# A change to a kernel

A Trainium2 kernel in raw Bass. Each change is traced through the code before it is run; then its result is given, and at the end why.

## The inputs

From the reference program:

~~~python
kernel_name = 'mk_prb_d1_jaxref_r8_eb7d6d'
~~~

The reference program's inputs, by name, type and shape:

~~~text
L0_attn_x: float32 [4, 1024, 128]
L0_attn_norm_g: float32 [128]
L0_attn_norm_b: float32 [128]
L0_attn_qw: float32 [128, 128]
L0_attn_kw: float32 [128, 128]
L0_attn_vw: float32 [128, 128]
L0_attn_ow: float32 [128, 128]
L0_attn_ob: float32 [128]
L0_attn_ffn_norm_g: float32 [128]
L0_attn_ffn_norm_b: float32 [128]
L0_attn_w1: float32 [256, 128]
L0_attn_b1: float32 [256]
L0_attn_w2: float32 [128, 256]
L0_attn_b2: float32 [128]
L0_ffn_wqkv: float32 [2, 128, 1536]
L0_ffn_q_scale: float32 [2, 64]
L0_ffn_k_scale: float32 [2, 64]
L0_ffn_wo: float32 [2, 512, 128]
L0_ffn_ln_g: float32 [2, 128]
L0_ffn_ln_b: float32 [2, 128]
L0_ffn_w1: float32 [2, 128, 682]
L0_ffn_b1: float32 [2, 682]
L0_ffn_w2: float32 [2, 341, 128]
L0_ffn_b2: float32 [2, 128]
~~~

## The kernel

This version passes the check below. Parts that the changes do not touch are left out, as marked.

~~~python
from contextlib import ExitStack
import concourse.bass as bass
import numpy as np
from concourse import mybir
F32 = mybir.dt.float32
BF16 = mybir.dt.bfloat16
ALU = mybir.AluOpType
ACT = mybir.ActivationFunctionType
AX = mybir.AxisListType
P = 128
NB = 4
T = 1024
NT = T // P
D = 128
# ... lines 15 to 18 left out
DEPTH = 2
H, DH = 8, 64
INNER = H * DH
WIN = 64
HID = int(D * 4 * 2 / 3)
CHUNKS = [(0, 128), (128, 128), (256, HID - 256)]
NC = len(CHUNKS)
EPS = 1e-5
MASKED = -1e30
C_ID, C_GRP, C_GQ, C_GK, C_BD, C_VM, C_CAUSAL = 0, 128, 256, 384, 512, 640, 768
# ... lines 29 to 31 left out
MASK_END = 3 * P + WIN
def constants():
# ... lines 34 to 52 left out
    half = np.arange(0, DH, 2, dtype=f)
# ... lines 54 to 63 left out
    tab = np.stack([cos * sc * f(8), cos / sc, sin * sc * f(8), sin / sc], 1).astype(f)
    tab = tab.reshape(NT, P, 4, DH).transpose(1, 0, 2, 3)
    own = (i[:WIN, None] >= i[None, :WIN])
    before = (i[:WIN, None] <= i[None, :WIN])
# ... lines 68 to 73 left out
    return cst, np.ascontiguousarray(tab), np.ascontiguousarray(mask)
def need(eng, sem, value):
    if isinstance(value, int) and value <= 0:
        return
    eng.wait_ge(sem, value)
def program(nc, a, out):
    with ExitStack() as ctx:
        def sb(name, shape, dt=F32):
            return ctx.enter_context(nc.sbuf_tensor(name, shape, dt))
        def sem(name):
            return ctx.enter_context(nc.semaphore(name))
        cst = sb("cst", [P, C_END])
        ident = cst[:, C_ID:C_ID + P]
# ... lines 87 to 91 left out
        value_mask = cst[:, C_VM:C_VM + BL].rearrange("p (h d) -> p h d", h=NG)
        place_mask = cst[:, C_HM:C_HM + NG]
        group_mask = cst[:, C_GM:C_GM + NG]
        state_decay = cst[:, C_SD:C_SD + 1]
        hidden = sb("hidden", [P, NC * NB * P])
# ... lines 97 to 103 stand in the diff
        wqkv = sb("wqkv", [P, DEPTH, 3 * INNER])
        wo = sb("wo", [P, DEPTH, 4, D])
        w1 = sb("w1", [P, DEPTH, 2 * HID])
        w2 = sb("w2", [P, DEPTH, NC, D])
        b1c = sb("b1c", [P, DEPTH, 2, NC])
        b1e = sb("b1e", [P, DEPTH, 2, NC])
        col = sb("col", [P, 16])
        COLS = {"ng": 0, "nb": 1, "ob": 2, "fg": 3, "fb": 4, "b1a": 5, "b2a": 7,
                "lg": 8, "lb": 10, "b2": 12, "b2sum": 14}
        def c(name, k=0):
            return col[:, COLS[name] + k:COLS[name] + k + 1]
        aT = sb("aT", [P, 8, P])
        x = sb("x", [P, NB, NT, D])
        x1T = x[:, :, :, :].rearrange("p b t d -> p b (t d)")
        xnT = sb("xnT", [P, NB, 1 + T])
        x2T = sb("x2T", [P, NB, 1 + T])
        mv = sb("mv", [P, NT, NB, 2])
        vpe = sb("vpe", [P, NT, NB])
        rstd = sb("rstd", [P, NT, NB])
        cbst = [sb("cbst0", [P, NB, 2, 6]), sb("cbst1", [P, NB, NT, 6])]
        xst = cbst[1]
# ... lines 125 to 130 left out
        gsh = [sb(f"gsh{k}", [P, NB]) for k in range(2)]
        hT = sb("hT", [P, NB, P])
        sq = sb("sq", [P, 2 * INNER])
        ss = sb("ss", [P, 2, 2 * H])
        rn = sb("rn", [P, 2, 2 * H])
# ... lines 136 to 142 stand in the diff
        vmix = [sb(f"vmix{b}", [P, H, DH + 1]) for b in range(NB)]
# ... lines 144 to 149 stand in the diff
        xr = sb("xr", [P, NB, 1 + P])
        lmv = sb("lmv", [P, NB, 2])
        lbst = sb("lbst", [P, NB, 6])
        lvar = sb("lvar", [P, NB])
        lrs = sb("lrs", [P, NB])
        hn = sb("hn", [P, NB, D])
# ... lines 156 to 158 left out
        hf = hidden[:, :].rearrange("p (k n) -> p k n", k=NC)
# ... lines 160 to 166 left out
        araw = pr[:, :, :, :].rearrange("p u h n -> p (u h) n")[:, 0:8, :]
        state = sb("state", [P, NB, BL])
        vx = sb("vx", [P, 2, NBL, P])
        kx = hidden[:, 0:2 * INNER].rearrange("p (u c j n) -> p u c j n", u=2, c=NBL, j=NG)
        qx = prT[:, :, :].rearrange("p h n -> p (h n)").rearrange("p (u c g n) -> p u c g n", u=2, c=NBL, g=NG)
        sm = m1[:, 0, :].rearrange("p (u c g n) -> p u c g n", u=2, c=NBL, g=NG)
        before = sb("before", [P, NB, NBL, BL])
        ayT = gg[:, 0, :]
        afh = avm[:, :, :, :].rearrange("p u c n -> p u (c n)")
        value_weights = aT[:, 2, :].rearrange("p (g h d) -> p g h d", g=NG, h=NG)
        fin = aqk[:, :, :, :].rearrange("p u g n -> p (u g) n")
        xs = sb("xs", [P, NB, D])
        osb = aqkT[:, :, :, :].rearrange("p u g n -> p (u g) n")
        pQK = ctx.enter_context(nc.psum_tensor("pQK", [P, 1024], F32))
        pV = ctx.enter_context(nc.psum_tensor("pV", [P, 512], F32))
        pT = ctx.enter_context(nc.psum_tensor("pT", [P, 1024], F32))
# ... lines 183 to 194 stand in the diff
        xst_done, st_done, var_done, rstd_done, xn_done, xnt_mm, xnt_ev, cs_done = (
            sem(n) for n in ("xst_done", "st_done", "var_done", "rstd_done", "xn_done", "xnt_mm", "xnt_ev", "cs_done"))
        awt_mm, awt_ev, be_mm, be_done, w1g_done, rope_done = (
            sem(n) for n in ("awt_mm", "awt_ev", "be_mm", "be_done", "w1g_done", "rope_done"))
        gn = [{n: sem(f"gn{k}_{n}") for n in ("agg", "dve", "mm", "var", "rs", "done")} for k in range(2)]
        LS = {n: sem(n) for n in (
            "carried", "v_kept", "h_ready", "qk_mm", "v_mm", "sq_done", "ss_done", "mul_done", "max_ss", "rn_done", "add_done",
            "qkn_done", "t_mm", "t_ev", "v_ev", "s_mm", "mx_done", "sub_done", "exp_done",
# ... lines 203 to 205 left out
        A = {n: sem(f"a_{n}") for n in (
            "xa", "qkv_mm", "sqq", "v", "floor", "rs", "qk", "t_mm", "t_ev", "vx_mm", "vx", "kx", "qx", "st_mm", "sm",
            "kv_mm", "kvm", "y_mm", "yt", "faded", "state", "ow_mm", "x1", "cs")}
        G = {n: sem(f"g_{n}") for n in ("xa", "w1_mm", "silu", "blend", "fin_mm", "xs", "osb", "out")}
        x_steps = a["L0_attn_x"].rearrange("b (t p) d -> t p b d", p=P)
        out_steps = out.rearrange("b (t p) d -> t p b d", p=P)
        block = ctx.enter_context(nc.Block())
        def need_apart(eng, sem, value):
# ... lines 214 to 220 stand in the diff
        def step_count(step):
            return NT * step[0] + step[1]
        def count(step, b):
            return NB * step_count(step) + b
        def is_first(step):
            return isinstance(step[1], int) and step[1] == 0
        def block_tile(ff):
            if ff == (0, NT - 1):
                return 0
            return ff[1] + 1 if ff and ff[0] == 1 and ff[1] + 1 < NT else None
        def is_start(step):
            return step[0] == 0 and is_first(step)
# ... lines 233 to 235 left out
        def run_bodies(eng, body):
            body((0, 0), None, None)
            body((0, 1), (0, 0), None)
            for t in range(2, NT):
                body((0, t), (0, t - 1), (0, t - 2))
            body((1, 0), (0, NT - 1), (0, NT - 2))
            body((1, 1), (1, 0), (0, NT - 1))
            for t in range(2, NT):
# ... lines 244 to 257 stand in the diff
                sp.dma_start(w2[:, l, 0:2, :], a["L0_ffn_w2"][l, 0:2 * P, :].rearrange("(c p) d -> p c d", p=P)).then_inc(w_ld, 16)
                sp.dma_start(w2[0:CHUNKS[2][1], l, 2, :], a["L0_ffn_w2"][l, 2 * P:HID, :]).then_inc(w_ld, 16)
            sp.dma_start(xs[:, :, :], x_steps[0]).then_inc(G["xs"], 16)
            sp.wait_ge(G["osb"], 1)
            sp.dma_start(out_steps[0], osb[:, :, :]).then_inc(G["out"], 16)
            with sp.Fori(1, NT) as t:
                sp.wait_ge(G["out"], 16 * t)
                sp.dma_start(xs[:, :, :], x_steps[t]).then_inc(G["xs"], 16)
                sp.wait_ge(G["osb"], t + 1)
                sp.dma_start(out_steps[t], osb[:, :, :]).then_inc(G["out"], 16)
            sp.wait_ge(G["out"], 16 * NT)
        def pool_slot(eng, new, old, ff, k):
            S = LS
            if old and k == 0 and not is_start(old):
# ... lines 272 to 276 left out
            if k == 0 and ff and ff[0] == 1:
# ... lines 278 to 280 left out
                eng.tensor_tensor(xr[:, :, 1:1 + P], xr[:, :, 1:1 + P], x1T[:, :, bass.ds(ff[1] * P, P)],
# ... lines 282 to 305 left out
        def pool_add(eng, n, k):
            S = LS
            eng.wait_ge(S["mul_done"], 2 * n + 2)
            eng.tensor_tensor(m1[:, k % 2, :], m1[:, k % 2, :], m2[:, :], ALU.add).then_inc(S["add_done"], 1)
        def pool_scale(eng, n, k):
# ... lines 311 to 314 left out
            eng.tensor_tensor(qkn[:, k % 2, :].rearrange("p (h d) -> p h d", d=DH),
                              m1[:, k % 2, :].rearrange("p (h d) -> p h d", d=DH),
                              rn[:, k % 2, :].unsqueeze(2).broadcast_to([P, 2 * H, DH]),
                              ALU.mult).then_inc(S["qkn_done"], 1)
# ... lines 319 to 338 left out
        def pool_state(eng, t):
            eng.wait_ge(A["y_mm"], 4 * t + 4)
            eng.tensor_tensor(state[:, :, :], state[:, :, :], state_decay.unsqueeze(2).broadcast_to([P, NB, BL]),
                              ALU.mult).then_inc(A["faded"], 1)
            eng.wait_ge(A["faded"], t + 1)
            eng.tensor_tensor(state[:, :, :], state[:, :, :], before[:, :, NBL - 1, :], ALU.add).then_inc(A["state"], 1)
        def pool_mask_qk(eng, t, b):
# ... lines 346 to 349 left out
            eng.tensor_tensor(kx[:, b % 2, :, :, :],
                              aqkT[:, b % 2, 1, :].rearrange("p (c n) -> p c n", c=NBL).unsqueeze(2).broadcast_to(shape),
                              place_mask.unsqueeze(1).unsqueeze(3).broadcast_to(shape), ALU.mult).then_inc(A["kx"], 1)
            need(eng, A["y_mm"], n - 1)
            eng.tensor_tensor(qx[:, b % 2, :, :, :],
                              aqkT[:, b % 2, 0, :].rearrange("p (c n) -> p c n", c=NBL).unsqueeze(2).broadcast_to(shape),
                              group_mask.unsqueeze(1).unsqueeze(3).broadcast_to(shape), ALU.mult).then_inc(A["qx"], 1)
        def pool_group_norm(eng, k):
            g = gn[k]
            eng.wait_ge(g["var"], 1)
            eng.tensor_tensor(grs[:, :], gtmp[:, 0, :], half_neg[:, 0:NB], ALU.pow).then_inc(g["rs"], 1)
        @block.gpsimd
        def _(eng):
# ... lines 363 to 366 left out
            eng.memset(xnT[:, :, 0:1], 0.0).then_inc(memset_done, 1)
            eng.memset(x2T[:, :, 0:1], 0.0).then_inc(memset_done, 1)
            for b in range(NB):
                eng.memset(kT[b][:, :, P:P + WIN], 0.0).then_inc(memset_done, 1)
                eng.memset(vmix[b][:, :, 0:DH], 0.0).then_inc(memset_done, 1)
                eng.memset(vown[b][:, :, DH:DH + 1], 1.0).then_inc(memset_done, 1)
# ... lines 373 to 401 stand in the diff
                if new and new[0] == 0:
                    pool_retention(eng, new[1], old)
            run_bodies(eng, body)
        def act_load_table(eng, function):
            place = (ACT.Gelu, ACT.Silu, ACT.Exp).index(function)
            eng.activation(warm[:, place:place + 1], half_neg[:, 0:1], function)
        def act_shift(eng, step, b):
            src = xnT if step[0] == 0 else x2T
            need(eng, LS["qk_mm"], count(step, b) - 3)
            for rows, back in ((slice(0, 64), 0), (slice(64, P), 1)):
                eng.activation(hT[rows, b, :], src[rows, b, bass.ds(step[1] * P + 1 - back, P)],
                               ACT.Copy).then_inc(LS["h_ready"], 1)
        def act_slot(eng, new, old, ff, k):
            S = LS
            if new:
                n = count(new, k)
                if k == 0:
# ... lines 419 to 427 stand in the diff
                step, b, m = turned
                eng.wait_ge(S["t_mm"], 2 * m + 1)
                if not is_start(step):
                    eng.wait_ge(S["carried"], m - 3)
                eng.activation(kT[b][:, :, 0:P], pT[:, 512:1024].rearrange("p (c n) -> p c n", c=4), ACT.Copy).then_inc(S["t_ev"], 1)
                eng.wait_ge(S["t_mm"], 2 * m + 2)
                eng.activation(qT[:, :, :], pT[:, 0:512].rearrange("p (c n) -> p c n", c=4), ACT.Copy).then_inc(S["t_ev"], 1)
            if new:
                if not is_start(new):
                    need(eng, S["o_mm"], n - 3)
                    eng.activation(vmix[k][64:P, :, 0:DH], vown[k][64:P, :, 0:DH], ACT.Copy).then_inc(S["v_kept"], 1)
                    eng.activation(kT[k][:, :, P:P + WIN], kT[k][:, :, WIN:P], ACT.Copy).then_inc(S["carried"], 1)
# ... lines 440 to 442 left out
                if not is_start(new):
                    eng.wait_ge(S["v_kept"], n - 3)
                values = pV[:, :].rearrange("p (h d) -> p h d", h=H)
                eng.activation(vown[k][:, :, 0:DH], values, ACT.Copy).then_inc(S["v_ev"], 1)
                eng.activation(vmix[k][0:64, :, 0:DH], values[0:64], ACT.Copy).then_inc(S["v_ev"], 1)
# ... lines 448 to 451 left out
            if weighted:
                eng.wait_ge(S["pt_mm"], weighted[2] + 1)
                eng.activation(prT[:, :, :], pT[:, :].rearrange("p (h n) -> p h n", h=H), ACT.Copy).then_inc(S["pt_ev"], 1)
            if k > 0:
                act_output(eng, old, k)
            if ff and k == 0:
# ... lines 458 to 463 stand in the diff
            if k == 0 and ff:
                act_load_table(eng, ACT.Gelu)
                act_gelu(eng, ff, 0)
            if new:
                eng.wait_ge(S["qk_mm"], n + 1)
                need(eng, S["ss_done"], n)
                eng.activation(sq[:, :], pQK[:, :], ACT.Square).then_inc(S["sq_done"], 1)
            if k == 0:
# ... lines 472 to 479 left out
                elif ff and old:
# ... lines 481 to 488 left out
        def act_retention_in(eng, t):
            need_apart(eng, A["vx_mm"], 4 * t)
            for b in range(NB):
                eng.activation(xa[:, b, :], xnT[:, b, bass.ds(t * P + 1, P)], ACT.Identity, bias=gsh[0][:, b:b + 1],
                               scale=gsc[0][:, b:b + 1]).then_inc(A["xa"], 1)
        def act_shift_residual(eng, step):
# ... lines 495 to 497 left out
            eng.activation(hs[0:64, :, :], xr[0:64, :, 1:1 + P], ACT.Copy).then_inc(S["hs"], 1)
            eng.activation(hs[64:P, :, :], xr[64:P, :, 0:P], ACT.Copy).then_inc(S["hs"], 1)
        def act_exp(eng, b, n):
            eng.wait_ge(LS["sub_done"], n + 1)
            eng.activation(pr[:, b % 2, :, :], pr[:, b % 2, :, :], ACT.Exp).then_inc(LS["exp_done"], 1)
        def act_output(eng, step, b):
            if step:
                eng.wait_ge(LS["ot_mm"], count(step, b) + 1)
                bank = pV if b == 0 else pM
                eng.activation(oT[:, :, :], bank[:, :].rearrange("p (c n) -> p c n", c=4), ACT.Copy).then_inc(LS["ot_ev"], 1)
# ... lines 508 to 537 left out
        def act_retention(eng, t, old):
            for k in range(NB):
                n = 4 * t + k
                eng.wait_ge(A["t_mm"], n + 1)
                need(eng, A["qx"], n - 1)
                eng.activation(aqkT[:, k % 2, :, :], pM[:, 0:256].rearrange("p (g n) -> p g n", g=2),
                               ACT.Copy).then_inc(A["t_ev"], 1)
# ... lines 545 to 552 left out
            eng.activation(ayT, pY, ACT.Copy).then_inc(A["yt"], 1)
        def act_block_in(eng, t):
            eng.wait_ge(gn[1]["done"], 1)
            need(eng, G["w1_mm"], 2 * t)
            for b in range(NB):
                eng.activation(xa[:, b, :], x1T[:, b, bass.ds(t * P, P)], ACT.Identity, bias=gsh[1][:, b:b + 1],
                               scale=gsc[1][:, b:b + 1]).then_inc(G["xa"], 1)
        def act_block_ffn(eng, t):
            for j in range(2):
                eng.wait_ge(G["w1_mm"], 2 * t + j + 1)
                eng.activation(afh[:, j, :], pQK[:, j * 512:(j + 1) * 512], ACT.Silu, bias=c("b1a", j)).then_inc(G["silu"], 1)
# ... lines 564 to 606 stand in the diff
                    act_slot(eng, new, old, ff, k)
                if new and new[0] == 0:
                    act_retention(eng, new[1], old)
            run_bodies(eng, body)
        def dve_rotate(eng, step, k, weighted, ff=None, normed=None):
# ... lines 612 to 614 left out
            cos = rope[l][:, t, 0:2, :].unsqueeze(2).broadcast_to([P, 2, H, DH])
            sin = rope[l][:, t, 2:4, :].rearrange("p g (s d) -> p g s d", s=2).unsqueeze(2).broadcast_to([P, 2, H, 2, 32])
            def turn(m, src, by, shape, **sizes):
                eng.tensor_tensor(m.rearrange(shape, g=2, h=H, **sizes), src, by, ALU.mult).then_inc(S["mul_done"], 1)
            def turn_cos():
                need(eng, S["add_done"], n - 1)
                need(eng, S["qkn_done"], n - 1)
                turn(m1[:, k % 2, :], qk, cos, "p (g h d) -> p g h d", d=DH)
            def turn_sin():
                need(eng, S["add_done"], n)
                turn(m2[:, :], rot, sin, "p (g h s d) -> p g h s d", s=2, d=32)
            def sum_squares():
                need(eng, S["max_ss"], n - 1)
                eng.tensor_reduce(ss[:, k % 2, :], sq[:, :].rearrange("p (h d) -> p h d", d=DH), AX.X,
# ... lines 629 to 653 left out
        def dve_scores(eng, b, n):
# ... lines 655 to 659 left out
            eng.tensor_tensor(pr[:, b % 2, :, :], sc, mx[:, :].unsqueeze(2).broadcast_to([P, H, P]),
                              ALU.subtract).then_inc(S["sub_done"], 1)
        def dve_output(eng, n):
# ... lines 663 to 665 left out
            eng.reciprocal(rec[:, :, :], po[:, :, :, DH]).then_inc(S["rec_done"], 1)
            eng.wait_ge(S["rec_done"], n + 1)
            eng.tensor_tensor(o[:, :].rearrange("p (c g d) -> p g c d", g=2, d=DH), po[:, :, :, 0:DH],
                              rec[:, :, :].unsqueeze(3).broadcast_to([P, 2, 4, DH]), ALU.mult).then_inc(S["o_done"], 1)
# ... lines 670 to 711 left out
        def dve_ln(eng, step):
            S, ct = LS, step_count(step)
            eng.wait_ge(S["ln_mm"], ct + 1)
            for b in range(NB):
                eng.bn_stats(lbst[:, b, :], pM[:, b * D:(b + 1) * D]).then_inc(S["ln_bst"], 1)
# ... lines 717 to 719 left out
        def dve_ln_apply(eng, step):
            S, ct = LS, step_count(step)
            eng.wait_ge(S["ln_rs"], ct + 1)
            for b in range(NB):
                eng.tensor_scalar(hn[:, b, :], pM[:, b * D:(b + 1) * D], lmv[:, b, 0:1], lrs[:, b:b + 1],
                                  ALU.subtract, ALU.mult).then_inc(S["hn_done"], 1)
        def dve_hidden(eng, step, k):
# ... lines 727 to 729 left out
            eng.scalar_tensor_tensor(out=hf[0:m, k, :], in0=pag[0:m, 0:512], scalar=b1e[0:m, l, 0, k:k + 1],
                                     in1=gg[0:m, k % 2, :], op0=ALU.add, op1=ALU.mult).then_inc(S["hf_done"], 1)
# ... lines 732 to 740 left out
        def dve_retention_qk(eng, t, b):
# ... lines 742 to 745 left out
            for g, dec in enumerate((decay_q, decay_k)):
                eng.scalar_tensor_tensor(out=aqk[:, b % 2, g, :], in0=qkv_banks[b % 2][:, g * P:(g + 1) * P],
                                         scalar=ars[:, b % 2, g:g + 1], in1=dec, op0=ALU.mult,
                                         op1=ALU.mult).then_inc(A["qk"], 1)
        def dve_retention(eng, t, old):
            eng.wait_ge(LS["qkn_done"], 4 * t + 3)
            for k in range(NB + 1):
                if k > 0:
                    dve_block_scores(eng, t, k - 1)
                if k < NB:
# ... lines 756 to 758 left out
                    eng.tensor_tensor(before[:, k, :, :], pS[:, 0:P].rearrange("p (c n) -> p c n", c=NBL),
                                      same_head, ALU.mult).then_inc(A["kvm"], 1)
# ... lines 761 to 764 left out
        def dve_block_scores(eng, t, b):
# ... lines 766 to 768 left out
            eng.tensor_tensor(sm[:, b % 2, :, :, :],
                              score_bank(b).rearrange("p (c g n) -> p c g n", c=NBL, g=NG),
                              causal.unsqueeze(1).unsqueeze(1).broadcast_to([P, NBL, NG, BL]),
                              ALU.mult).then_inc(A["sm"], 1)
        def dve_retention_out(eng, t):
# ... lines 774 to 778 left out
            for b in range(NB):
                eng.bn_stats(cbst[1][:, b, t, :], x1T[:, b, bass.ds(t * P, P)]).then_inc(A["cs"], 1)
# ... lines 781 to 785 left out
        def dve_group_norm(eng, k, gain_col, bias_col):
            dve_group_stats(eng, k)
            dve_group_spread(eng, k)
            dve_group_scale(eng, k, gain_col, bias_col)
        def group_step(eng, k, value, ins):
            ins.then_inc(gn[k]["dve"], 1)
            eng.wait_ge(gn[k]["dve"], value)
        def dve_group_stats(eng, k):
            for b in range(NB):
                eng.bn_aggr(cmv[:, b, :], cbst[k][:, b, :, :]).then_inc(gn[k]["agg"], 1)
            eng.wait_ge(gn[k]["agg"], NB)
            group_step(eng, k, 1, eng.tensor_copy(cst2[:, 0, :], cmv[:, :, 0]))
            group_step(eng, k, 2, eng.tensor_tensor(cst2[:, 1, :], cmv[:, :, 0], cmv[:, :, 0], ALU.mult))
            group_step(eng, k, 3, eng.tensor_tensor(cst2[:, 1, :], cst2[:, 1, :], cmv[:, :, 1], ALU.add))
        def dve_group_spread(eng, k):
            g = gn[k]
            eng.wait_ge(g["mm"], 1)
            group_step(eng, k, 4, eng.tensor_copy(gst[:, :, :], (pM, pV)[k][:, 0:2 * NB].rearrange("p (s b) -> p s b", s=2)))
            group_step(eng, k, 5, eng.tensor_tensor(gtmp[:, 1, :], gst[:, 0, :], gst[:, 0, :], ALU.mult))
            group_step(eng, k, 6, eng.tensor_tensor(gtmp[:, 0, :], gst[:, 1, :], gtmp[:, 1, :], ALU.subtract))
            eng.tensor_scalar(gtmp[:, 0, :], gtmp[:, 0, :], EPS, None, ALU.add).then_inc(g["var"], 1)
        def dve_group_scale(eng, k, gain_col, bias_col):
            g = gn[k]
            eng.wait_ge(g["rs"], 1)
            group_step(eng, k, 7, eng.tensor_scalar(gsc[k][:, :], grs[:, :], gain_col, None, ALU.mult))
            group_step(eng, k, 8, eng.tensor_tensor(gtmp[:, 1, :], gst[:, 0, :], gsc[k][:, :], ALU.mult))
            eng.tensor_scalar(gsh[k][:, :], gtmp[:, 1, :], -1.0, bias_col, ALU.mult, ALU.add).then_inc(g["done"], 1)
# ... lines 813 to 850 stand in the diff
                eng.tensor_tensor(c("b2sum"), c("b2", 1), c("b2a"), ALU.add).then_inc(be_done, 1)
                eng.wait_ge(be_mm, 1)
                pb = pM[:, 0:2 * DEPTH * NC].rearrange("p (l s k) -> p l s k", l=DEPTH, s=2)
                last = HID - 256
                eng.tensor_tensor(b1e[:, :, :, 0:2], pb[:, :, :, 0:2], b1c[:, :, :, 0:2], ALU.add).then_inc(be_done, 1)
                eng.tensor_tensor(b1e[0:last, :, :, 2], pb[0:last, :, :, 2], b1c[0:last, :, :, 2], ALU.add).then_inc(be_done, 1)
            def gain_into_ffn():
                for l in range(DEPTH):
                    eng.tensor_scalar(w1[:, l, :], w1[:, l, :], c("lg", l), None, ALU.mult).then_inc(w1g_done, 1)
# ... lines 860 to 870 stand in the diff
                    if new == (1, 0) and k == NB - 1:
                        dve_group_spread(eng, 1)
                    if new == (1, 1) and k == 0:
                        dve_group_scale(eng, 1, c("fg"), c("fb"))
                    dve_slot(eng, new, old, ff, k)
                    if k == 2 and new and is_start(new):
# ... lines 877 to 880 left out
        def pe_turn(eng, b, n):
            S = LS
            eng.wait_ge(S["qkn_done"], n + 1)
            need(eng, S["t_ev"], 2 * n)
            need(eng, S["pt_ev"], n - 1)
            for half in (1, 0):
                for j in range(4 * half, 4 * half + 4):
                    mm = eng.transpose(pT[:, j * P:(j + 1) * P], qkn[:, b % 2, j * P:(j + 1) * P], ident)
                mm.then_inc(S["t_mm"], 1)
        def pe_scores(eng, step, b, n):
            S = LS
            evicted, subtracted, weighed = (counted(eng, v) for v in (2 * n + 2, n, n - 1))
            eng.wait_ge(mask_done, 1)
# ... lines 894 to 896 left out
            if b == 2:
                eng.wait_ge(A["x1"], step[1] + 1 if step[0] == 0 else NT)
# ... lines 899 to 942 left out
        def pe_turn_output(eng, n, bank=pM):
# ... lines 944 to 949 left out
        def pe_wo(eng, l, n, bank=pM):
# ... lines 951 to 954 left out
        def pe_slot(eng, new, old, ff, k):
# ... lines 956 to 964 left out
            if new:
# ... lines 966 to 970 left out
                if new == (1, 0) and k == NB - 1:
                    eng.wait_ge(gn[1]["dve"], 4)
                eng.matmul(pV[:, :], hT[:, k, :], wqkv[:, l, 1024:1536], start=True, stop=True).then_inc(S["v_mm"], 1)
            if block is not None:
                need(eng, S["mul_done"], 2 * n if new else 0)
                eng.wait_ge(G["xa"], 4 * block + 4)
                for j in range(2):
                    eng.matmul(pQK[:, j * 512:(j + 1) * 512], aT[:, 4 + j, :], xa[:, :, :], start=True,
# ... lines 979 to 983 left out
            if k == 0 and ff:
                ct = step_count(ff)
                eng.wait_ge(S["hn_done"], NB * ct + NB)
                for b in range(NB):
                    mm = eng.transpose(pM[:, b * P:(b + 1) * P], hn[:, b, :], ident)
                mm.then_inc(S["hnt_mm"], 1)
            if k > 0 and old:
                if k == 1 and ff:
                    eng.wait_ge(S["x2_done"], step_count(ff) + 1)
                if k == 2 and block_ffn:
# ... lines 994 to 999 stand in the diff
                pe_group_norm(eng, 1)
            if new:
                need(eng, S["mul_done"], 2 * n)
                if block is not None:
# ... lines 1004 to 1011 left out
            if k == 0:
                if ff:
                    pe_hidden(eng, ff, (0, 1), turned, weighted)
                if old:
                    if new:
                        eng.wait_ge(S["v_ev"], 2 * n + 2)
                    pe_turn_output(eng, count(old, 0), pV)
# ... lines 1019 to 1029 left out
            if k == 1 and block_ffn:
                eng.wait_ge(S["x2_done"], NT + ff[1] + 1)
# ... lines 1032 to 1120 left out
        def pe_block_output(eng, t, b):
# ... lines 1122 to 1135 left out
            for c_ in range(NBL):
                for g in range(NG):
                    rows, col0 = slice(BL * g, BL * g + BL), b * P + c_ * BL
# ... lines 1139 to 1141 left out
        def pe_block_scores(eng, t, b):
# ... lines 1143 to 1147 left out
            need(eng, A["sm"], n - 1)
# ... lines 1149 to 1152 left out
        def pe_retention_out(eng, t):
            eng.wait_ge(A["yt"], t + 1)
            eng.matmul(pS[:, 0:512], aT[:, 3, :], ayT[:, :], start=True, stop=True).then_inc(A["ow_mm"], 1)
        def pe_group_norm(eng, k):
            eng.wait_ge(gn[k]["dve"], 3)
# ... lines 1158 to 1180 stand in the diff
                for l in range(DEPTH):
                    for s in range(2):
                        for k, (lo, m) in enumerate(CHUNKS):
                            place = (l * 2 + s) * NC + k
# ... lines 1185 to 1203 stand in the diff
                        eng.wait_ge(w1g_done, DEPTH)
                    pe_retention(eng, new[1], old)
            run_bodies(eng, body)
_INS = ["L0_attn_x", "L0_attn_norm_g", "L0_attn_norm_b", "L0_attn_qw", "L0_attn_kw", "L0_attn_vw", "L0_attn_ow",
        "L0_attn_ob", "L0_attn_ffn_norm_g", "L0_attn_ffn_norm_b", "L0_attn_w1", "L0_attn_b1", "L0_attn_w2",
        "L0_attn_b2", "L0_ffn_wqkv", "L0_ffn_q_scale", "L0_ffn_k_scale", "L0_ffn_wo", "L0_ffn_ln_g", "L0_ffn_ln_b",
        "L0_ffn_w1", "L0_ffn_b1", "L0_ffn_w2", "L0_ffn_b2"]
def kernel(**inputs):
# ... lines 1212 to 1214 left out
    cst, tab, mask = constants()
    arrays = {"k_cst": cst, "k_tab": tab, "k_mask": mask}
# ... lines 1217 to 1219 left out
    out = nc.dram_tensor("out_0", (NB, T, D), F32, kind="ExternalOutput").ap()
# ... lines 1221 to 1223 left out
~~~

## The check

Each version is built for the chip and then run in the instruction-level simulator with its race detector on. The run must end, and the outputs must be finite and agree with the reference within bounds. A version can fail by a data race, a semaphore race, a deadlock, NaN or inf, wrong values, a read of memory that it has not written, or a refusal by the build. The simulator fills memory that was never written with NaN and refuses most reads of bytes that still belong to an earlier tile.

## Change 1, to the kernel above

~~~diff
--- before.py
+++ after.py
@@ -97,7 +97,7 @@
         mask32 = hidden[:, 0:MASK_END]
         mask16 = sb("mask16", [P, MASK_END], BF16)
         tab = sb("tab", [P, NT, 4, DH])
-        gain = hidden[:, MASK_END:MASK_END + DEPTH * 2 * DH].rearrange("p (l g d) -> p l g d", l=DEPTH, g=2)
+        gain = sb("gain", [P, DEPTH, 2, DH])
         rope = [sb("rope0", [P, NT, 4, DH]), tab]
         warm = sb("warm", [P, 3])
         half_neg = sb("half_neg", [P, NB * NT])
@@ -136,7 +136,6 @@
         m1 = sb("m1", [P, 2, 2 * INNER])
         m2 = sb("m2", [P, 2 * INNER])
         qkn = sb("qkn", [P, 2, 2 * INNER])
-        xn = m1[:, :, 0:NB * D].rearrange("p u (b d) -> p u b d", b=NB)
         qT = sb("qT", [P, 4, P])
         kT = [sb(f"kT{b}", [P, 4, P + WIN]) for b in range(NB)]
         vown = [sb(f"vown{b}", [P, H, DH + 1]) for b in range(NB)]
@@ -144,6 +143,7 @@
         mx = sb("mx", [P, H])
         pr = sb("pr", [P, 2, H, P])
         prT = sb("prT", [P, H, P])
+        xn = pr[:, 1, :, :].rearrange("p h n -> p (h n)").rearrange("p (u b d) -> p u b d", u=2, b=NB)
         rec = sb("rec", [P, 2, 4])
         o = sb("o", [P, INNER])
         oT = sb("oT", [P, 4, P])
@@ -183,12 +183,13 @@
         pS = ctx.enter_context(nc.psum_tensor("pS", [P, 1024], F32))
         pM = ctx.enter_context(nc.psum_tensor("pM", [P, 512], F32))
         ffn_banks = (pT, pS, pT)
-        xn_banks = (pM, pV)
+        xn_banks = (pS[:, 0:512], pS[:, 512:1024])
         qkv_banks = (pV[:, :], pT[:, 512:1024])
         pY = pS[:, 512:1024]
         def score_bank(b):
             return pQK[:, 512 * (b % 2):512 * (b % 2) + 512]
-        x_ld = [sem(f"x_ld{b}") for b in range(NB)]
+        x_ld = [sem(f"x_ld{t}") for t in range(NT)]
+        mask_ld, tab_rest_ld = sem("mask_ld"), sem("tab_rest_ld")
         cst_ld, tab_ld, aw_ld, wqkv_ld, w1_ld, w_ld, gain_ld, col_ld = (
             sem(n) for n in ("cst_ld", "tab_ld", "aw_ld", "wqkv_ld", "w1_ld", "w_ld", "gain_ld", "col_ld"))
         memset_done, mask_done = sem("memset_done"), sem("mask_done")
@@ -214,7 +215,7 @@
             if isinstance(value, int):
                 return need(eng, sem, value)
             register = eng.to_reg(value)
-            eng.wait_ge(cst_ld, 32)
+            eng.wait_ge(cst_ld, 16)
             eng.wait_ge(sem, register)
         def counted(eng, value):
             return value if isinstance(value, int) else eng.to_reg(value)
@@ -244,14 +245,36 @@
                 body((1, t), (1, t - 1), (1, t - 2))
             body(None, (1, NT - 1), (1, NT - 2))
             body(None, None, (1, NT - 1))
+        PAIRS = (slice(0, 1), slice(1, 2), slice(2, 4), slice(4, 6), slice(6, 8))
+        FEED = ((0, 1), (2, 3), (4, 5, 6, 7))
         @block.sync
         def _(sp):
-            for b in range(NB):
-                sp.dma_start(x[:, b, :, :], a["L0_attn_x"][b].rearrange("(t p) d -> p t d", p=P)).then_inc(x_ld[b], 16)
-            sp.dma_start(tab[:, :, :, :], a["k_tab"]).then_inc(tab_ld, 16)
+            def load_tile(t):
+                sp.dma_start(x[:, :, t, :], x_steps[t]).then_inc(x_ld[t], 16)
+            def column(name, ap, k=1):
+                with nc.allow_non_contiguous_dma(reason="one value per partition"):
+                    sp.dma_start(col[:, COLS[name]:COLS[name] + k], ap).then_inc(col_ld, 16)
+            load_tile(0)
+            load_tile(1)
             sp.dma_start(wqkv[:, 0, :], a["L0_ffn_wqkv"][0]).then_inc(wqkv_ld, 16)
+            sp.dma_start(tab[:, 0, :, :], a["k_tab"][:, 0, :, :]).then_inc(tab_ld, 16)
+            for t in range(2, NT):
+                load_tile(t)
+            for name, arg in (("ng", "norm_g"), ("nb", "norm_b"), ("ob", "ob"), ("fg", "ffn_norm_g"),
+                              ("fb", "ffn_norm_b"), ("b2a", "b2")):
+                column(name, a["L0_attn_" + arg].rearrange("(p o) -> p o", o=1))
+            column("b1a", a["L0_attn_b1"].rearrange("(c p) -> p c", p=P), 2)
+            for name, arg in (("lg", "ln_g"), ("lb", "ln_b"), ("b2", "b2")):
+                column(name, a["L0_ffn_" + arg].rearrange("l p -> p l"), 2)
             for l in range(DEPTH):
                 sp.dma_start(w1[:, l, :], a["L0_ffn_w1"][l]).then_inc(w1_ld, 16)
+            with nc.allow_non_contiguous_dma(reason="one value per partition"):
+                for l in range(DEPTH):
+                    for s in range(2):
+                        row = a["L0_ffn_b1"][l, s * HID:(s + 1) * HID]
+                        sp.dma_start(b1c[:, l, s, 0:2], row[0:256].rearrange("(c p) -> p c", p=P)).then_inc(col_ld, 16)
+                        sp.dma_start(b1c[0:HID - 256, l, s, 2:3], row[256:HID].rearrange("(p o) -> p o", o=1)).then_inc(col_ld, 16)
+            sp.dma_start(tab[:, 1:NT, :, :], a["k_tab"][:, 1:NT, :, :]).then_inc(tab_rest_ld, 16)
             sp.dma_start(wqkv[:, 1, :], a["L0_ffn_wqkv"][1]).then_inc(w_ld, 16)
             for l in range(DEPTH):
                 sp.dma_start(wo[:, l, :, :], a["L0_ffn_wo"][l].rearrange("(c p) d -> p c d", p=P)).then_inc(w_ld, 16)
@@ -373,29 +396,46 @@
                 eng.memset(vmix[b][:, :, DH:DH + 1], 1.0).then_inc(memset_done, 1)
             eng.memset(xr[:, :, 0:1], 0.0).then_inc(memset_done, 1)
             eng.wait_ge(memset_done, 7 + 4 * NB)
-            for half in range(2):
-                steps = slice(half * NT // 2, (half + 1) * NT // 2)
+            def scale_of(i):
+                steps = PAIRS[i]
                 eng.wait_ge(st_done, NB * steps.stop)
                 eng.tensor_scalar(vpe[:, steps, :], mv[:, steps, :, 1], EPS, None, ALU.add).then_inc(var_done, 1)
-                eng.wait_ge(var_done, half + 1)
+                eng.wait_ge(var_done, i + 1)
                 eng.tensor_tensor(rstd[:, steps, :], vpe[:, steps, :],
                                   half_neg[:, :].rearrange("p (t b) -> p t b", b=NB)[:, steps, :],
                                   ALU.pow).then_inc(rstd_done, 1)
-            eng.wait_ge(tab_ld, 16)
-            eng.wait_ge(gain_ld, 16 * 4)
-            for l in range(DEPTH):
-                for g in range(2):
-                    eng.tensor_tensor(rope[l][:, :, g, :], tab[:, :, g, :],
-                                      gain[:, l, g, :].unsqueeze(1).broadcast_to([P, NT, DH]),
+            def rope_part(l, steps, gs=range(2)):
+                size = steps.stop - steps.start
+                for g in gs:
+                    eng.tensor_tensor(rope[l][:, steps, g, :], tab[:, steps, g, :],
+                                      gain[:, l, g, :].unsqueeze(1).broadcast_to([P, size, DH]),
                                       ALU.mult).then_inc(rope_done, 1)
                     for s in range(2):
-                        eng.tensor_tensor(rope[l][:, :, 2 + g, 32 * s:32 * s + 32], tab[:, :, 2 + g, 32 * s:32 * s + 32],
-                                          gain[:, l, g, 32 - 32 * s:64 - 32 * s].unsqueeze(1).broadcast_to([P, NT, 32]),
+                        eng.tensor_tensor(rope[l][:, steps, 2 + g, 32 * s:32 * s + 32],
+                                          tab[:, steps, 2 + g, 32 * s:32 * s + 32],
+                                          gain[:, l, g, 32 - 32 * s:64 - 32 * s].unsqueeze(1).broadcast_to([P, size, 32]),
                                           ALU.mult).then_inc(rope_done, 1)
+            def feed(k):
+                if k == 0:
+                    scale_of(0)
+                    eng.wait_ge(tab_ld, 16)
+                    eng.wait_ge(gain_ld, 16 * 4)
+                    rope_part(0, slice(0, 1))
+                    scale_of(1)
+                    scale_of(2)
+                elif k < 3:
+                    scale_of(k + 2)
+                else:
+                    pool_group_norm(eng, 0)
+                    eng.wait_ge(tab_rest_ld, 16)
+                    rope_part(0, slice(1, NT))
             def body(new, old, ff):
                 for k in range(NB):
-                    if k == 1 and new and is_start(new):
-                        pool_group_norm(eng, 0)
+                    if new and is_start(new):
+                        feed(k)
+                    if new in ((0, 1), (0, 2)) and k == NB - 1:
+                        eng.wait_ge(LS["qkn_done"], NB)
+                        rope_part(1, slice(0, NT), (new[1] - 1,))
                     if new == (1, 0) and k == NB - 1:
                         pool_group_norm(eng, 1)
                     pool_slot(eng, new, old, ff, k)
@@ -419,9 +459,7 @@
                     if new[0] == 1:
                         eng.wait_ge(S["x2_done"], new[1] + 1)
                     act_shift(eng, new, 0)
-            if k == NB - 1 and new and new[0] == 0:
-                if is_start(new):
-                    eng.wait_ge(gn[0]["done"], 1)
+            if k == NB - 1 and new and new[0] == 0 and not is_start(new):
                 act_retention_in(eng, new[1])
             turned = at(new, old, k - 2)
             if turned:
@@ -458,6 +496,9 @@
                 eng.wait_ge(S["hnt_mm"], step_count(ff) + 1)
                 eng.activation(hnT[:, :], pM[:, :], ACT.Copy).then_inc(S["hnt_ev"], 1)
             if k == NB - 1 and new and new[0] == 0:
+                if is_start(new):
+                    eng.wait_ge(gn[0]["done"], 1)
+                    act_retention_in(eng, 0)
                 act_retention_project(eng, new[1], 0)
             if k == 0 and turned:
                 act_exp(eng, b, m)
@@ -564,43 +605,31 @@
         @block.scalar
         def _(eng):
             eng.dma_start(cst[:, :], a["k_cst"]).then_inc(cst_ld, 16)
-            eng.dma_start(mask32, a["k_mask"]).then_inc(cst_ld, 16)
+            for g, n in enumerate(("q_scale", "k_scale")):
+                for l in range(DEPTH):
+                    eng.dma_start(gain[:, l, g, :], a["L0_ffn_" + n][l:l + 1, :].broadcast_to([P, DH])).then_inc(gain_ld, 16)
+            eng.dma_start(mask32, a["k_mask"]).then_inc(mask_ld, 16)
             for k, n in enumerate(("qw", "kw", "vw", "ow")):
                 eng.dma_start(araw[:, k, :], a["L0_attn_" + n]).then_inc(aw_ld, 16)
             eng.dma_start(araw[:, 4:6, :], a["L0_attn_w1"].rearrange("(c p) d -> p c d", p=P)).then_inc(aw_ld, 16)
             eng.dma_start(araw[:, 6:8, :], a["L0_attn_w2"].rearrange("p (c d) -> p c d", c=2)).then_inc(aw_ld, 16)
-            def column(name, ap, k=1):
-                with nc.allow_non_contiguous_dma(reason="one value per partition"):
-                    eng.dma_start(col[:, COLS[name]:COLS[name] + k], ap).then_inc(col_ld, 16)
-            for name, arg in (("ng", "norm_g"), ("nb", "norm_b"), ("ob", "ob"), ("fg", "ffn_norm_g"),
-                              ("fb", "ffn_norm_b"), ("b2a", "b2")):
-                column(name, a["L0_attn_" + arg].rearrange("(p o) -> p o", o=1))
-            column("b1a", a["L0_attn_b1"].rearrange("(c p) -> p c", p=P), 2)
-            for name, arg in (("lg", "ln_g"), ("lb", "ln_b"), ("b2", "b2")):
-                column(name, a["L0_ffn_" + arg].rearrange("l p -> p l"), 2)
-            for g, n in enumerate(("q_scale", "k_scale")):
-                for l in range(DEPTH):
-                    eng.dma_start(gain[:, l, g, :], a["L0_ffn_" + n][l:l + 1, :].broadcast_to([P, DH])).then_inc(gain_ld, 16)
-            with nc.allow_non_contiguous_dma(reason="one value per partition"):
-                for l in range(DEPTH):
-                    for s in range(2):
-                        row = a["L0_ffn_b1"][l, s * HID:(s + 1) * HID]
-                        eng.dma_start(b1c[:, l, s, 0:2], row[0:256].rearrange("(c p) -> p c", p=P)).then_inc(col_ld, 16)
-                        eng.dma_start(b1c[0:HID - 256, l, s, 2:3], row[256:HID].rearrange("(p o) -> p o", o=1)).then_inc(col_ld, 16)
-            for g in range(2):
-                eng.wait_ge(awt_mm, g + 1)
-                eng.activation(aT[:, 4 * g:4 * g + 4, :], pT[:, 512 * g:512 * g + 512].rearrange("p (k n) -> p k n", k=4),
-                               ACT.Copy).then_inc(awt_ev, 1)
-            eng.wait_ge(memset_done, 5)
-            with eng.Fori(0, NT // 2) as half:
-                for u in range(2):
-                    t = 2 * half + u
+            def feed(k):
+                for t in FEED[k]:
                     eng.wait_ge(xnt_mm, t + 1)
-                    eng.activation(xnT[:, :, bass.ds(t * P + 1, P)], xn_banks[u][:, :].rearrange("p (b n) -> p b n", b=NB),
+                    eng.activation(xnT[:, :, t * P + 1:t * P + 1 + P], xn_banks[t % 2].rearrange("p (b n) -> p b n", b=NB),
                                    ACT.Copy).then_inc(xnt_ev, 1)
+                if k == 0:
+                    eng.wait_ge(xnt_ev, 1)
+                if k == 2:
+                    for g in range(2):
+                        eng.wait_ge(awt_mm, g + 1)
+                        eng.activation(aT[:, 4 * g:4 * g + 4, :], pT[:, 512 * g:512 * g + 512].rearrange("p (k n) -> p k n", k=4),
+                                       ACT.Copy).then_inc(awt_ev, 1)
             eng.wait_ge(memset_done, 7 + 4 * NB)
             def body(new, old, ff):
                 for k in range(NB):
+                    if new and is_start(new) and k < NB - 1:
+                        feed(k)
                     if k == NB - 1 and new and is_start(new):
                         eng.wait_ge(be_done, 3)
                         eng.wait_ge(col_ld, 16 * 18)
@@ -813,38 +842,56 @@
             eng.wait_ge(g["done"], 1)
         @block.vector
         def _(eng):
-            for b in range(NB):
-                eng.wait_ge(x_ld[b], 16)
-                with eng.Fori(0, NT // 4) as quad:
-                    for u in range(4):
-                        t = 4 * quad + u
-                        eng.bn_stats(xst[:, b, t, :], x[:, b, t, :]).then_inc(xst_done, 1)
-            eng.wait_ge(xst_done, NB * NT)
-            for t in range(NT):
+            def tile_stats(t):
+                eng.wait_ge(x_ld[t], 16)
+                for b in range(NB):
+                    eng.bn_stats(xst[:, b, t, :], x[:, b, t, :]).then_inc(xst_done, 1)
+                eng.wait_ge(xst_done, NB * t + NB)
                 for b in range(NB):
                     eng.bn_aggr(mv[:, t, b, :], xst[:, b, t, :]).then_inc(st_done, 1)
-            eng.wait_ge(cst_ld, 32)
-            eng.tensor_copy(mask16[:, :], mask32).then_inc(mask_done, 1)
-            eng.wait_ge(rstd_done, 1)
-            def normalize(half):
-                for u in range(2):
-                    t = 2 * half + u
-                    need(eng, xnt_mm, t - 1)
-                    for b in range(NB):
-                        eng.tensor_scalar(xn[:, u, b, :], x[:, b, t, :], mv[:, t, b, 0:1], rstd[:, t, b:b + 1],
-                                          ALU.subtract, ALU.mult).then_inc(xn_done, 1)
-            for half in range(NT // 4):
-                normalize(half)
-            eng.wait_ge(rstd_done, 2)
-            with eng.Fori(NT // 4, NT // 2) as half:
-                normalize(half)
-            eng.wait_ge(rope_done, 6 * DEPTH)
-            def input_stats():
-                eng.wait_ge(xnt_ev, NT)
+            def normalize(t):
+                eng.wait_ge(rstd_done, 1 + [t in range(p.start, p.stop) for p in PAIRS].index(True))
+                need(eng, xnt_mm, t - 1)
                 for b in range(NB):
-                    for h in range(2):
-                        eng.bn_stats(cbst[0][:, b, h, :], xnT[:, b, 1 + h * T // 2:1 + (h + 1) * T // 2]).then_inc(cs_done, 1)
-                eng.wait_ge(cs_done, NB * 2)
+                    eng.tensor_scalar(xn[:, t % 2, b, :], x[:, b, t, :], mv[:, t, b, 0:1], rstd[:, t, b:b + 1],
+                                      ALU.subtract, ALU.mult).then_inc(xn_done, 1)
+            def feed(k):
+                if k == 0:
+                    tile_stats(0)
+                    tile_stats(1)
+                    normalize(0)
+                    tile_stats(2)
+                    normalize(1)
+                    tile_stats(3)
+                    eng.wait_ge(cst_ld, 16)
+                    eng.wait_ge(mask_ld, 16)
+                    eng.tensor_copy(mask16[:, :], mask32).then_inc(mask_done, 1)
+                    eng.wait_ge(rope_done, 6)
+                elif k == 1:
+                    normalize(2)
+                    tile_stats(4)
+                    normalize(3)
+                    tile_stats(5)
+                elif k == 2:
+                    normalize(4)
+                    tile_stats(6)
+                    normalize(5)
+                    tile_stats(7)
+                    input_stats(0)
+                    normalize(6)
+                    normalize(7)
+                    input_stats(1)
+                    dve_group_stats(eng, 0)
+                else:
+                    bias_into_ffn()
+                    dve_group_spread(eng, 0)
+                    dve_group_scale(eng, 0, c("ng"), c("nb"))
+            def input_stats(h):
+                eng.wait_ge(xnt_ev, NT // 2 * (h + 1))
+                for b in range(NB):
+                    eng.bn_stats(cbst[0][:, b, h, :], xnT[:, b, 1 + h * T // 2:1 + (h + 1) * T // 2]).then_inc(cs_done, 1)
+                if h:
+                    eng.wait_ge(cs_done, NB * 2)
             def bias_into_ffn():
                 eng.wait_ge(w1_ld, 16 * DEPTH)
                 eng.wait_ge(col_ld, 16 * (10 + 8))
@@ -860,11 +907,11 @@
             def body(new, old, ff):
                 for k in range(NB):
                     if new and is_start(new):
-                        if k == 0:
-                            input_stats()
-                        if k == 1:
-                            bias_into_ffn()
-                            dve_group_norm(eng, 0, c("ng"), c("nb"))
+                        feed(k)
+                    if new == (0, 1) and k == 0:
+                        eng.wait_ge(rope_done, 12)
+                    if new == (1, 0) and k == 0:
+                        eng.wait_ge(rope_done, 18)
                     if new == (1, 0) and k == 1:
                         eng.wait_ge(A["cs"], NB * NT)
                         dve_group_stats(eng, 1)
@@ -994,6 +1041,9 @@
                     eng.wait_ge(G["osb"], ff[1] + 1)
                 pe_turn_output(eng, count(old, k))
             if k == NB - 1 and new and new[0] == 0:
+                if is_start(new):
+                    eng.wait_ge(be_done, 3)
+                    pe_group_norm(eng, 0)
                 pe_retention_project(eng, new[1], 0)
             if new == (1, 0) and k == 2:
                 eng.wait_ge(S["v_ev"], 2 * n + 2)
@@ -1158,23 +1208,28 @@
             eng.matmul((pM, pV)[k][:, 0:2 * NB], group_avg, cst2[:, :, :], start=True, stop=True).then_inc(gn[k]["mm"], 1)
         @block.tensor
         def _(eng):
-            eng.wait_ge(cst_ld, 32)
-            eng.wait_ge(aw_ld, 16 * 6)
-            for g in range(2):
-                for j in range(4):
-                    mm = eng.transpose(pT[:, g * 512 + j * P:g * 512 + (j + 1) * P], araw[:, 4 * g + j, :], ident)
-                mm.then_inc(awt_mm, 1)
-            def transpose_normalized(half):
-                for u in range(2):
-                    t = 2 * half + u
+            eng.wait_ge(cst_ld, 16)
+            def turn_weights_in():
+                eng.wait_ge(aw_ld, 16 * 6)
+                for g in range(2):
+                    for j in range(4):
+                        mm = eng.transpose(pT[:, g * 512 + j * P:g * 512 + (j + 1) * P], araw[:, 4 * g + j, :], ident)
+                    mm.then_inc(awt_mm, 1)
+            def feed(k):
+                for t in FEED[k]:
                     eng.wait_ge(xn_done, 4 * t + 4)
                     need(eng, xnt_ev, t - 1)
                     for b in range(NB):
-                        mm = eng.transpose(xn_banks[u][:, b * P:(b + 1) * P], xn[:, u, b, :], ident)
+                        mm = eng.transpose(xn_banks[t % 2][:, b * P:(b + 1) * P], xn[:, t % 2, b, :], ident)
                     mm.then_inc(xnt_mm, 1)
-            transpose_normalized(0)
-            with eng.Fori(1, NT // 2) as half:
-                transpose_normalized(half)
+                if k == 0:
+                    eng.wait_ge(wqkv_ld, 16)
+                if k == 2:
+                    turn_weights_in()
+                    bias_through_w1()
+                    eng.wait_ge(xnt_ev, NT)
+                    eng.wait_ge(awt_ev, 2)
+                    eng.wait_ge(w_ld, 16 * (1 + 3 * DEPTH))
             def bias_through_w1():
                 eng.wait_ge(w1_ld, 16 * DEPTH)
                 eng.wait_ge(col_ld, 16 * (10 + 8))
@@ -1185,19 +1240,11 @@
                             mm = eng.matmul(pM[0:m, place:place + 1], w1[:, l, s * HID + lo:s * HID + lo + m], c("lb", l),
                                             start=True, stop=True)
                 mm.then_inc(be_mm, 1)
-            eng.wait_ge(wqkv_ld, 16)
-            eng.wait_ge(awt_ev, 2)
-            eng.wait_ge(xnt_ev, NT)
-            eng.wait_ge(mask_done, 1)
             eng.wait_ge(memset_done, 7 + 4 * NB)
             def body(new, old, ff):
                 for k in range(NB):
-                    if new and is_start(new) and k == 1:
-                        bias_through_w1()
-                    if new and is_start(new) and k == 2:
-                        eng.wait_ge(be_done, 3)
-                        pe_group_norm(eng, 0)
-                        eng.wait_ge(w_ld, 16 * (1 + 3 * DEPTH))
+                    if new and is_start(new) and k < NB - 1:
+                        feed(k)
                     pe_slot(eng, new, old, ff, k)
                 if new and new[0] == 0:
                     if is_start(new):
~~~

### Trace

1. The diff, hunk by hunk:
- `gain` becomes its own buffer (256 floats, 1 KiB); it was a view of `hidden`.
- `xn` moves from `m1` to `pr[:, 1]`.
- `xn_banks` moves from `pM`, `pV` to the two banks of `pS`.
- `x_ld` goes per tile, and `mask_ld` and `tab_rest_ld` are new.
- `need_apart` waits for `cst_ld` 16.
- SP loads per tile and takes over the columns and `b1c`.
- Pool gets `scale_of`, `rope_part` and `feed`.
- ACT waits for `gn[0]["done"]` later, and its setup moves into `feed`.
- The DVE setup moves into `feed`, with `bias_into_ffn` and the spread at k=3.
- In PE, group norm 0 moves into slot 3, and transposes, weight turns and bias go into `feed`.

2. DMA counts. `cst_ld` receives one load: 16. `mask_ld`: 16. `gain_ld`: 4 loads, wait 64. `col_ld`: 6+1+3 columns and 8 pieces of `b1c`, 18 loads against `16 * 18`. `w_ld`: 1+2+4 = 7 loads against `16 * (1 + 3 * DEPTH)`. `x[:, :, t, :]` is [128, 4, 128], the shape of `x_steps[t]`. All agree. SBUF grows by 1 KiB; the total cannot be formed, because many allocations are left out.

3. Do `xn` and `araw` overlap? `araw` is the first 8 rows of `(u h)`, that is `pr[:, 0]`; `xn` is `pr[:, 1]`, 1024 floats. They are disjoint. Slot reuse: `need(eng, xnt_mm, t - 1)` before writing tile t. Tile 2 waits for 1 (tile 0 turned) and tile 7 waits for 6 (tile 5 turned). When do scores write `pr`? ACT has `turned = at(new, old, k - 2)`, so batch 0 belongs to slot 2. `pe_scores` waits for `A["x1"]` at b=2, which `dve_retention_out` raises in the next step's slot 0, after the retention that follows slot 3, so PE cannot score b=2 before the next step; PE runs the same lag. The score matmuls follow PE `feed(2)`, which reads both halves of `pr`. The Trainium skill, in its TensorE page, states that matmuls start and complete in program order, so the subtract that follows them is ordered after those reads.

4. Banks. `pS[:, 0:512]` and `pS[:, 512:1024]` are one 2 KiB bank each. Tile t waits `xnt_ev` t-1 before overwriting its bank, and PE `feed(2)` ends on `xnt_ev` NT before scores enter `pS`. `turn_weights_in` fills `pT` in `feed(2)`: could batch 0's q/k still be there? At a lag of one slot, b=2 would sit in `pT` through retention, whose `qkv_banks` uses `pT[:, 512:1024]`, while ACT evicts it only in the next slot 0. So the turn has lag two and comes after `awt_ev` 2. Bias uses `pM`; the group matmul waits for `be_done` 3, after both `b1e` reads.

5. Statistics chain. `scale_of` waits for `st_done` 4, 8, 16, 24, 32. In DVE `feed(0)`, tiles 0 and 1 give 8; `normalize(0)` needs `rstd_done` 1 and `normalize(1)` needs 2, both in Pool `feed(0)`. Tile 3 gives 16, releasing `scale_of(2)`. In `feed(1)`, `normalize(2)` and `normalize(3)` need 3; tile 5 gives 24 and Pool raises 4. In `feed(2)`, tiles 4 and 5 need 4, and tile 7 gives 32 before `normalize(6)` needs 5. `input_stats(0)` needs `xnt_ev` 4, given by ACT `feed(1)`. No cycle appears.

6. ACT reading its own `xnT`: `feed(0)` ends with `xnt_ev` 1, enough for `act_shift` of step 0 (columns 0 to 128, tile 0 plus the zero column, whose memset is awaited). Later tiles are covered by `gn[0]["done"]`, which follows `input_stats(1)` and its wait for 8.

7. Rope. The first part gives 6 increments, the rest of layer 0 another 6 (12), and layer 1 gives 3 per g over steps (0,1) and (0,2), total 18. The waits are 6, 12, 18. `rope[1]` is `tab`, altered in place only after the layer 0 reads on Pool, which the wait `eng.wait_ge(LS["qkn_done"], NB)` before `rope_part(1, ...)` covers. The rest of `tab` is awaited with `tab_rest_ld`. `gain` no longer shares bytes with `kx`, which matters because it is read at (0,2).

8. Does slot 3 close a cycle? DVE `feed(3)` waits for `be_mm`, then `gn.mm`; Pool waits for `var`; ACT waits for `be_done` 3 before its slot. `be_mm` comes from PE `feed(2)`. PE's group matmul needs `be_done` 3 and `gn.dve` 3, given by DVE before it waits for `gn.mm`. Ahead of it, PE may turn b=1, needing `qkn_done` 2. `dve_retention` waits `4 * t + 3` right after slot 3, so Pool lags at most one slot and b=1 is scaled by slot 2. ACT's evictions for b=1 come before its moved `gn[0]["done"]` wait. The exact position of `pe_turn` is in left-out lines; nothing printed puts it behind the projection.

9. `gain_into_ffn` scales `w1` in place and has no wait in its body. Its call site is left out; the block `if k == 2 and new and is_start(new):` is the likely place. `bias_into_ffn`, which held the `w1_ld`, `col_ld` and `be_mm` waits, now runs later, at k=3. Could the scaling race with the DMA or with PE's bias matmuls? DVE slot 2 rotates n=2 from `pQK`, hence after `qk_mm` 3 or ACT's square of it. PE issues that matmul after `feed(2)`, where `bias_through_w1` waited for `w1_ld` and `col_ld` 288 and read `w1`. With in-order matmul completion, load and reads both precede the scaling. The order is transitive but real.

10. Mask: DVE waits for `mask_ld`, copies, and raises `mask_done`; `pe_scores` waits for it. Pool's `kx` over `hidden` follows retention transposes issued after that, so the mask bytes are already read. `gn` values: stats give 3, spread 4 to 6, scale 7 and 8, still in that order.

11. No fault is met on the printed lines. The riskiest new access is `gain_into_ffn` on `w1` ahead of the moved `bias_into_ffn`; it is closed by `mm.then_inc(be_mm, 1)` standing in PE order before the slot 2 q/k matmul that DVE needs. The remaining doubts are the hidden order inside slot 3 and the unformed SBUF total. The forecast is a pass.

Verdict before the run: it passes the check (chance of passing: 77 in 100).

### Result

The version passed the check. It also gave the right result on a Trainium2 chip.

## Why change 1 passed

A near version failed with a data race:

~~~text
RaceCondition: Single-core race (core 0)
READ(xnT) without proper synchronization with prior op WRITE(xnT) which is Activation instruction #13, but this READ is only synchronized with Activation instructions through #0.
Prior Instruction I-1273 : ACT Activation wait:S[xnt_mm]>=1 out=[dt.float32@xnT_set+1:[[4100, 128], [1025, 4], [1, 128]]] in=[dt.float32@pS_set:[[1024, 128], [1, 512]], 0, 1, 0] func=ActivationFunctionType.Copy  update:S[xnt_ev]++1
Current Instruction I-1276 : ACT Activation out=[dt.float32@hT_set:[[512, 64], [1, 128]]] in=[dt.float32@xnT_set+1:[[4100, 64], [1, 128]], 0, 1, 0] func=ActivationFunctionType.Copy  update:S[h_ready]++1
~~~

From that version to this one:

~~~diff
--- before.py
+++ after.py
@@ -619,4 +619,6 @@
                     eng.activation(xnT[:, :, t * P + 1:t * P + 1 + P], xn_banks[t % 2].rearrange("p (b n) -> p b n", b=NB),
                                    ACT.Copy).then_inc(xnt_ev, 1)
+                if k == 0:
+                    eng.wait_ge(xnt_ev, 1)
                 if k == 2:
                     for g in range(2):
~~~

The place that could break most easily is ACT reading its own fresh output. In start slot 0, ACT `feed(0)` copies tiles 0 and 1 from the `pS` banks into `xnT`. `act_shift` then reads `xnT` into `hT` on the same engine. For rows 0 to 63 of batch 0 the read starts at column 1, inside the tile 0 block that was just written.

The line that keeps it right is `eng.wait_ge(xnt_ev, 1)` at the end of `if k == 0:`. The tile 0 copy carries the first `xnt_ev` increment, so a value of 1 means that copy has completed. Step 0 reads only columns 0 to 128, so tile 1 is not needed there.

The near version lacks exactly those two lines. Its message names the pair: I-1273, the ACT copy that waits `xnt_mm` >= 1 and writes `xnT`, and I-1276, the ACT copy from `xnT` to `hT`, synchronized with Activation only through #0.

The deciding rule is that, matmuls on TensorE apart, queue order on one engine does not order a read after a write. The message shows the checker applying it. The Trainium skill's VectorE page reports stale same-engine reads measured without a semaphore, including one ScalarE case (an accumulator output used as the next `scale`). No chip run of this ACT pair without the wait is shown.

The trace in hindsight. Step 6 decided it: it found ACT reading its own `xnT` and closed it with the wait for `xnt_ev` 1, the line whose absence makes the near version race. Step 11 ranked `gain_into_ffn` as riskier. Recounted: 18 column loads (10 and 8), `w_ld` 7, rope 6, 12, 18, and scale thresholds 4, 8, 16, 24, 32 all agree.

Steps 3, 4, 8 and 9 rested partly on left-out lines: the lag of `pe_turn`, its place in slot 3, and where `gain_into_ffn` is called. The passing run settles that the build accepts the SBUF total and that the checked program neither races nor hangs there; the exact placement stays unprinted.

To carry over. When setup work is moved into a slot so that ACT copies a tile and then reads it soon after, look for a wait on the copy's own completion semaphore between the two, and check that its count covers the columns read.
